# A change to a kernel

A Trainium2 kernel in raw Bass. Each change is traced through the code before it is run; then its result is given, and at the end why.

## The inputs

From the reference program:

~~~python
kernel_name = 'mk_seq_postln_d1_jaxref_r4_864b27'
_drawn_inputs = setup_inputs
def setup_inputs(seed: int=0):
    np.random.seed(seed)
    _w = jnp.asarray
    def _L0_attn_setup():
        import jax, jax.numpy as jnp
        import numpy as np
        B, L, DM = (4, 512, 256)
        key = jax.random.key(seed)
        ks = jax.random.split(key, 13)
        n = lambda k, shape, s=1.0: jax.random.normal(k, shape, dtype=jnp.float32) * s
        W_SCALE = 0.02
        K_SCALE = 0.02
        return {'u': n(ks[0], (B, L, DM)), 'Wq': n(ks[1], (DM, DM), W_SCALE), 'bq': n(ks[2], (DM,), W_SCALE), 'Wk': n(ks[3], (DM, DM), W_SCALE), 'bk': n(ks[4], (DM,), W_SCALE), 'Wv': n(ks[5], (DM, DM), W_SCALE), 'bv': n(ks[6], (DM,), W_SCALE), 'k_kernel': n(ks[7], (DM, L), K_SCALE), 'k_D': n(ks[8], (DM,)), 'ssm_kernel': n(ks[9], (DM, L), K_SCALE), 'D': n(ks[10], (DM,)), 'Wo': n(ks[11], (DM, DM), W_SCALE), 'bo': n(ks[12], (DM,), W_SCALE)}
    _L0_attn_in = _L0_attn_setup()
    def _L0_ffn_setup():
        import jax, jax.numpy as jnp
        import numpy as np
        import math
        BETA = 0.9
        THRESHOLD = 1.0
        NUM_STEPS = 5
        ALPHA = 2.0
        @jax.custom_vjp
        def spike_fn(u):
            return (u > 0).astype(u.dtype)
        def _spike_fwd(u):
            return (spike_fn(u), u)
        def _spike_bwd(u, g):
            s = jnp.pi / 2.0 * ALPHA * u
            return (g * (ALPHA / 2.0) / (1.0 + s * s),)
        spike_fn.defvjp(_spike_fwd, _spike_bwd)
        key = jax.random.key(seed)
        k1, k2, k3 = jax.random.split(key, 3)
        n_embd = 256
        x = jax.random.normal(k1, (4, 512, n_embd), dtype=jnp.float32)
        W_fc = jax.random.normal(k2, (4 * n_embd, n_embd), dtype=jnp.float32) / math.sqrt(n_embd)
        W_proj = jax.random.normal(k3, (n_embd, 4 * n_embd), dtype=jnp.float32) / math.sqrt(4 * n_embd)
        return {'x': x, 'W_fc': W_fc, 'W_proj': W_proj}
    _L0_ffn_in = _L0_ffn_setup()
    _d = {'L0_attn_u': _L0_attn_in['u'], 'L0_attn_Wq': _L0_attn_in['Wq'], 'L0_attn_bq': _L0_attn_in['bq'], 'L0_attn_Wk': _L0_attn_in['Wk'], 'L0_attn_bk': _L0_attn_in['bk'], 'L0_attn_Wv': _L0_attn_in['Wv'], 'L0_attn_bv': _L0_attn_in['bv'], 'L0_attn_k_kernel': _L0_attn_in['k_kernel'], 'L0_attn_k_D': _L0_attn_in['k_D'], 'L0_attn_ssm_kernel': _L0_attn_in['ssm_kernel'], 'L0_attn_D': _L0_attn_in['D'], 'L0_attn_Wo': _L0_attn_in['Wo'], 'L0_attn_bo': _L0_attn_in['bo'], 'L0_ffn_W_fc': _L0_ffn_in['W_fc'], 'L0_ffn_W_proj': _L0_ffn_in['W_proj']}
    _x0 = _d['L0_attn_u']
    _d['L0_attn_u'] = jax.random.normal(jax.random.fold_in(jax.random.key(seed), 1), (16, 512, 256), dtype=_x0.dtype)
    del _x0
    return _d
def setup_inputs(seed=0):
    import zlib
    import numpy as np
    out = dict(_drawn_inputs(seed))
    spreads = {}
    factors = {'L0_attn_bq': 8.0,
     'L0_attn_bk': 8.0,
     'L0_attn_bv': 8.0,
     'L0_attn_k_kernel': 5.25,
     'L0_attn_k_D': 2.704,
     'L0_attn_ssm_kernel': 5.227}
    for name, (base, spread) in spreads.items():
        noise = np.random.default_rng([zlib.crc32(name.encode()), seed]).standard_normal(out[name].shape)
        drawn = base * np.exp(spread * noise) if base else spread * noise
        out[name] = jnp.asarray(drawn.astype(out[name].dtype))
    for name, factor in factors.items():
        out[name] = (out[name] * factor).astype(out[name].dtype)
    return out
~~~

## The kernel

This version passes the check below. Parts that the changes do not touch are left out, as marked.

~~~python
from contextlib import ExitStack
import concourse.bass as bass
from concourse import mybir
ALU = mybir.AluOpType
ACT = mybir.ActivationFunctionType
F32 = mybir.dt.float32
F16 = mybir.dt.float16
BF16 = mybir.dt.bfloat16
I32 = mybir.dt.int32
AX = mybir.AxisListType
P = 128
B, L, D, F = 16, 512, 256, 1024
NI = L // P
DT = D // P
FT = F // P
TOK = B * L
COL = NI * B
CH = 32
NC = D // CH
G = 8
GPC = CH // G
NG = D // G
HG = G // 2
HP = P // 2
QP = P // 4
ROWS = P + D * 2 * L
NCOPY = 16
SLICE = G * 2 * L
AHEAD = 8
NKP = 2 * AHEAD
NU = 8
UP = TOK // NU
BOTH = 4
PIECES = 2
EPS = 1e-5
X1S = 2.0 ** 10
cW, cK1, cK2, cF, cP, cH, cLK, cLV, cBK, cBV, cL1 = range(11)
NST = 11
# ... lines 39 to 41 left out
    def spikes(bits):
        y = np.array(bits, np.int32).view(np.float32)
        mem, n = np.float32(0.0), 0
        for _ in range(5):
            reset = one if mem > one else np.float32(0.0)
            mem = np.float32(np.float32(np.float32(beta * mem) + y) - reset)
            n += bool(mem > one)
        return n
# ... lines 50 to 60 left out
def build(nc, uT, u, wcat, wk_n, wv_n, bias, bo, k1, k2, kd1, kd2, woT, wfT, wpT, out):
    theta = spike_thresholds()
    STAIRS = 2 * len(theta)
    w16_dram = nc.dram_tensor("w16_dram", [P, NC, 2, DT * 3 * CH], F16, kind="Internal").ap()
    ksplit_dram = nc.dram_tensor("ksplit_dram", [2, D * 2 * L], F16, kind="Internal").ap()
    kpad_dram = nc.dram_tensor("kpad_dram", [2, NCOPY, ROWS], F16, kind="Internal").ap()
    with ExitStack() as ctx:
        def sb(name, shape, dt):
            return ctx.enter_context(nc.sbuf_tensor(name, shape, dt))
        def sem(name):
            return ctx.enter_context(nc.semaphore(name))
        qy = sb("qy", [P, D * COL], F32)
        ident = sb("ident", [P, P], F32)
        ident16 = sb("ident16", [P, P], BF16)
        part_max = sb("part_max", [P, 16], F32)
        all_max = sb("all_max", [P, 16], F32)
        u_maxima = sb("u_maxima", [P, NU + 2], F32)
        u_max = sb("u_max", [P, 1], F32)
        data_max = sb("data_max", [P, 4], F32)
        w_scale = sb("w_scale", [P, 6], F32)
        w_unscale = sb("w_unscale", [P, 6], F32)
        d_scale = sb("d_scale", [P, 3], F32)
        d_unscale = sb("d_unscale", [P, 3], F32)
        relu_scale = sb("relu_scale", [P, 1], F32)
        scratch = sb("scratch", [P, 16], F32)
        read_factor = sb("read_factor", [P, 8], F32)
        stair_at = sb("stair_at", [P, 8], F32)
        cell = sb("cell", [P, 2], F32)
        eps = sb("eps", [P, NI], F32)
        half_neg = sb("half_neg", [P, NI], F32)
        KB = 256
        arena = sb("arena", [P, 628 * KB // 4], F32)
        at = [0]
        def part(kb, dt, pattern=None, **dims):
            a = arena[:, int(at[0]):int(at[0] + kb * KB)]
            at[0] += kb * KB
            if dt != F32:
                a = a.bitcast(dt)
            return a.rearrange(pattern, **dims) if pattern else a
# ... lines 100 to 111 left out
        T = part(8 * 8, F16, "p (k c a n) -> p k c a n", k=8, c=HG, a=2)
        step_st = k16[:, 0, 0:P]
        at[0] = 0
        w16 = part(6, F16, "p (c a x) -> p c a x", c=NC, a=2)
        at[0] = t_at + 4 * 8 * KB
        k_st = part(8, F32, "p (c t n) -> p c t n", c=2, t=DT)
        ksplit = part(8, F16, "p (c t a n) -> p c t a n", c=2, t=DT, a=2)
        w_st = part(6, F32, "p (c x) -> p c x", c=NC)
        wn_st = part(4, F32, "p (c t n) -> p c t n", c=2, t=DT)
        kd_st = part(0.25, F32)[:, 0:2 * DT].rearrange("p (c t) -> p c t", c=2)
        at[0] = 0
        wf16 = part(8, F16, "p (a t n) -> p a t n", a=2, t=DT)
        wp16 = part(8, F16, "p (a t n) -> p a t n", a=2, t=FT)
        spread_max = part(0.5, F32)
        at[0] = 20 * KB
        stage_at = at[0]
        wf_st = part(8, F32, "p (t n) -> p t n", t=DT)
        wp_st = part(8, F32, "p (t n) -> p t n", t=FT)
        at[0] = stage_at
        h_square = part(8, F32, "p (r n) -> p r n", r=4)
        h16 = part(16, F16, "p (a f n) -> p a f n", a=2, f=FT)
        yT = part(4, F32, "p (t n) -> p t n", t=DT)
        wo = part(2, F32, "p (t n) -> p t n", t=DT)
        bo_b = part(1, F32)
        sum1 = part(4, F32, "p (i n) -> p i n", i=NI)
        u_bo = part(8, F32, "p (r i n) -> p r i n", r=2, i=NI)
# ... lines 138 to 149 left out
        ps = ctx.enter_context(nc.psum_tensor("ps", [P, 8, 512], F32))
        PA = ps[:, 0:4, :]
        PAS = (PA, ps[:, 4:8, :])
        PC1 = ps[:, 4:6, :]
        PC2 = ps[:, 6:8, :]
        PT = ps[:, 0:2, :]
        PW = ps[:, 2:4, :]
        PN = PW.rearrange("p a (i n) -> p (a i) n", n=D)
        PH = ps[:, 4:6, :]
        PD = ps[:, 6:8, :]
        ld_k, ld_w, ld_b, ld_wf, ld_wp, ld_wo = (sem(n) for n in ("ld_k", "ld_w", "ld_b", "ld_wf", "ld_wp", "ld_wo"))
        ld_u = [sem(f"ld_u{n}") for n in range(NU)]
        id_zero, id_done, part_max_done, all_max_done = (
            sem(n) for n in ("id_zero", "id_done", "part_max_done", "all_max_done"))
        u_maxima_done, u_max_done, scales1, scale_u, scales2 = (
            sem(n) for n in ("u_maxima_done", "u_max_done", "scales1", "scale_u", "scales2"))
        part_max2_done, turned2, spread2, all_max2_done, scales3 = (
            sem(n) for n in ("part_max2_done", "turned2", "spread2", "all_max2_done", "scales3"))
        all_max2_read = sem("all_max2_read")
        vlink = sem("vlink")
        w_scaled, w_hi, w_lo, f_hi, f_lo = (sem(n) for n in ("w_scaled", "w_hi", "w_lo", "f_hi", "f_lo"))
        u_hi, u_lo, u_scaled, u_lo_pool = (sem(n) for n in ("u_hi", "u_lo", "u_scaled", "u_lo_pool"))
        kpad_zero, kpad_hi, kpad_lo, kpad_head, ksplit_out, w16_out = (
            sem(n) for n in ("kpad_zero", "kpad_hi", "kpad_lo", "kpad_head", "ksplit_out", "w16_out"))
        kpad_out = [sem(f"kpad_out{n}") for n in range(NKP)]
        t_in = [sem(f"t_in{n}") for n in range(4)]
        t2_in = [sem(f"t2_in{n}") for n in range(4)]
        t2_zero = sem("t2_zero")
        t_zero, c1_masked, c2_masked, c2_copied = (
            sem(n) for n in ("t_zero", "c1_masked", "c2_masked", "c2_copied"))
# ... lines 180 to 196 left out
            sem(n) for n in ("x_turned", "x_hi", "x_lo", "up_done", "relu_ready"))
        square_ready, h_hi, h_lo, down_done, stair, counts_turned = (
            sem(n) for n in ("square_ready", "h_hi", "h_lo", "down_done", "stair", "counts_turned"))
        stored = [sem(f"stored{n}") for n in range(2)]
        block = ctx.enter_context(nc.Block())
        GC = G * COL
        u_st = qy[:, :].rearrange("p (t n) -> p t n", t=DT)
        y_by_token = qy[:, :].rearrange("p (d i b) -> p i d b", d=D, i=NI)
        POOL_PIECES = (5, 7)
        def quarter_of(a, quarter):
            return a.rearrange("p (m b) -> p m b", b=B)[:, :, 4 * quarter:4 * quarter + 4]
        def dense(a):
            return a.rearrange("p (m b) -> p m b", b=4)
        def group_in(buf, s):
            nth = s % GPC
            return buf[:, :, nth] if s % PAIR < GPC else buf[:, nth]
        def keys_of(s):
            return group_in(kbuf, s).rearrange("p q (m b) -> p q m b", b=4)
        def by_quarter(a):
            return a.rearrange("p (m q b) -> p q m b", q=GPC, b=4)
        def windows1_of(s, half):
            return T[:, s % 2 * 2 + half]
        def windows2_of(s, half):
            return T[:, 4 + s % 2 * 2 + half].rearrange("p (t c) a n -> p t (c a) n", t=2)
        def shifted(windows):
            t = windows.rearrange("p c a n -> p (c a) n")
            return t[HP:P, :, HP:L], t[0:HP, :, 0:L - HP]
        def widened(windows, n):
            return windows[n:2 * n, :, :, n:L], windows[0:n, :, :, 0:L - n]
        PAIR = 2 * GPC
        def phase1(eng, step):
            with eng.Fori(0, NC // 2 - 1) as pair:
                for s in range(PAIR):
                    step(s, pair * PAIR, True)
            last = (NC // 2 - 1) * PAIR
            for s in range(PAIR):
                step(s, last, s < GPC)
        @block.sync
        def _(sp):
            for c, k in enumerate((k1, k2)):
                sp.dma_start(k_st[:, c], k.rearrange("(t p) n -> p t n", p=P)).then_inc(ld_k, 16)
            sp.dma_start(w_st, wcat).then_inc(ld_w, 16)
            for c, w in enumerate((wk_n, wv_n)):
                sp.dma_start(wn_st[:, c], w.rearrange("(t p) n -> p t n", p=P)).then_inc(ld_w, 16)
            for n in range(NU):
                sp.dma_start(u_st[:, :, n * UP:(n + 1) * UP],
                             uT.rearrange("(t p) n -> p t n", p=P)[:, :, n * UP:(n + 1) * UP]).then_inc(ld_u[n], 16)
            def spread(g):
                at, n = g * SLICE, SLICE // 16
                for conv in range(2):
                    src = ksplit_dram[conv, at:at + SLICE].rearrange("(r n) -> r n", n=n)
                    dst = kpad_dram[conv, :, P + at:P + at + SLICE].rearrange("k (r n) -> r k n", n=n)
                    sp.dma_start(dst, src.unsqueeze(1).to_broadcast([16, NCOPY, n])).then_inc(kpad_out[g % NKP], 16)
            def load_windows(conv, half, g):
                row = HG * 2 * L
# ... lines 252 to 260 left out
                else:
                    for n in range(PIECES):
                        sp.dma_start(windows1_of(g, half)[0:HP, n * c:(n + 1) * c].rearrange("p c a n -> p (c a n)"),
                                     bass.AP(first.tensor, first.offset + n * run,
                                             [[ROWS - HP // NCOPY, NCOPY], [-1, HP // NCOPY], [1, run]])
                                     ).then_inc(t_in[g % 2 * 2 + half], 16)
            def load_w(chunk, dst, done):
                sp.dma_start(dst.rearrange("p a t x -> p (a t x)"),
                             w16_dram[:, chunk:chunk + 1].rearrange("p c a x -> p (c a x)")).then_inc(done, 16)
            sp.wait_ge(w16_out, 16)
            load_w(0, wcur, ld_wcur)
# ... lines 272 to 283 left out
            def load_windows2(g, half):
                if g >= 2:
                    sp.wait_ge(c2_half, 2 * (g - 2) + half + 1)
                load_windows(1, half, g)
            for half in range(2):
                load_windows2(1, half)
            def load_u(b, r):
                sp.dma_start(u_bo[:, r], u[bass.ds(b * NI, NI)].rearrange("i p n -> p i n")).then_inc(ld_u_seq[r], 16)
            for s in range(NG):
                chunk = s // GPC + 2
# ... lines 294 to 314 left out
            def store(b, r):
                sp.wait_ge(out_ready, b + 1)
                sp.dma_start(out[bass.ds(b * NI, NI)].rearrange("i p n -> p i n"), out_buf[:, r]).then_inc(stored[r], 16)
            def next_u(b, r):
                sp.wait_ge(sum1_ready, b - 1)
                load_u(b, r)
# ... lines 321 to 334 left out
        def _(act):
            for c, d in enumerate((kd1, kd2)):
                act.dma_start(kd_st[:, c], d.rearrange("(t p) -> p t", p=P),
                              allow_slow_non_contiguous=True).then_inc(ld_k, 16)
            act.dma_start(bias_b.rearrange("p c s d -> p (c s d)"), bias.partition_broadcast(P)).then_inc(ld_b, 16)
            def as_pairs(dst, src):
                return dst.bitcast(F32), src.bitcast(F32)
            act.wait_ge(id_done, 2)
            nc.scalar.activation(*as_pairs(causal, step_st), ACT.Copy).then_inc(causal_done, 1)
            act.wait_ge(scales1, 1)
            nc.scalar.activation(w_st, w_st, ACT.Copy, scale=w_scale[:, cW:cW + 1]).then_inc(w_scaled, 1)
            act.wait_ge(w_scaled, 1)
            nc.scalar.activation(w16[:, :, 0], w_st, ACT.Copy).then_inc(w_hi, 1)
            for c in range(2):
                nc.scalar.activation(k_st[:, c], k_st[:, c], ACT.Copy,
                                     scale=w_scale[:, cK1 + c:cK1 + c + 1]).then_inc(w_scaled, 1)
            for c in range(2):
                act.wait_ge(w_scaled, c + 2)
                nc.scalar.activation(ksplit[:, c, :, 0], k_st[:, c], ACT.Copy).then_inc(kpad_hi, 1)
            act.wait_ge(w_lo, 1)
            act.wait_ge(w_hi, 1)
# ... lines 356 to 371 left out
            def k_part(g):
                act.wait_ge(keys_read, GPC * (g // GPC + 1))
                if g >= 1:
                    act.wait_ge(c1_half, 2 * (g - 1) + 2)
                nc.scalar.activation(by_quarter(k16[:, 0]), keys_of(g), ACT.Copy).then_inc(k_hi, 1)
            def copy_windows(s, g, half):
                act.wait_ge(c1_masked, 2 * g + half + 1)
                nc.scalar.activation(*as_pairs(*shifted(windows1_of(s, half))), ACT.Copy).then_inc(c1_copied[half], 1)
            def copy_windows2(g, half):
                act.wait_ge(c2_widened, 2 * g + half + 1)
                nc.scalar.activation(*as_pairs(*widened(windows2_of(g, half), HP)), ACT.Copy).then_inc(c2_copied, 1)
            def step(s, g):
                if g + 1 < NG:
                    k_part(g + 1)
                act.wait_ge(kv_ready, g + 1)
                nc.scalar.activation(kv16[:, s % 2, 0], kv, ACT.Copy).then_inc(kv_hi, 1)
                if 0 < g < NG - 1:
                    copy_windows(s + 1, g + 1, 0)
                if 0 < g < NG - GPC - 1:
                    copy_windows(s + 1, g + 1, 1)
                for half in range(2):
                    copy_windows2(g, half)
# ... lines 394 to 400 left out
            def y_turn(i):
                act.wait_ge(y_turned, i + 1)
                nc.scalar.activation(yT, PT, ACT.Copy).then_inc(yT_ready, 1)
            def norm(half, i, r):
                src, dst = (sum1, x1[:, r]) if half == 0 else (x2, out_buf[:, r])
                act.wait_ge((shift1_ready, shift2_ready)[half], i + 1)
                for j in range(NI):
                    last = nc.scalar.activation(dst[:, j], src[:, j], ACT.Identity, bias=neg_mean[:, half, j:j + 1],
                                                scale=inv_root[:, half, j:j + 1])
                last.then_inc((x1_ready, out_ready)[half], 1)
            def x_turn(i, r):
                act.wait_ge(x_turned, i + 1)
                nc.scalar.activation(x16[:, r, 0], PT, ACT.Copy, scale=X1S).then_inc(x_hi, 1)
            def hidden_relu(i, f):
                act.wait_ge(up_done, i * FT + f + 1)
                if not isinstance(i, int) or i >= 1:
                    act.wait_ge(square_ready, i * FT + f - FT + 1)
                nc.scalar.activation(relu_h[:, f], PH[:, f % 2], ACT.Relu, scale=read_factor[:, 4:5]).then_inc(relu_ready, 1)
            def hidden_hi(i, f):
                act.wait_ge(square_ready, i * FT + f + 1)
                nc.scalar.activation(h16[:, 0, f], h_square[:, f % 4], ACT.Copy).then_inc(h_hi, 1)
            HI_LAG = 3
# ... lines 423 to 463 left out
        def _(pool):
            nc.gpsimd.memset(ident[:, :], 0.0).then_inc(id_zero, 1)
            nc.gpsimd.memset(zeros, 0.0).then_inc(kpad_zero, 1)
            nc.gpsimd.memset(step_st, 1.0).then_inc(id_zero, 1)
            nc.gpsimd.memset(half_neg[:, :], -0.5).then_inc(id_zero, 1)
            nc.gpsimd.memset(eps[:, :], EPS).then_inc(id_zero, 1)
            pool.wait_ge(id_zero, 4)
            nc.gpsimd.affine_select(out=ident[:, :], in_=ident[:, :], compare_op=ALU.not_equal, fill=1.0,
                                    base=0, pattern=[[-1, P]], channel_multiplier=1).then_inc(id_done, 1)
            nc.gpsimd.affine_select(out=step_st, in_=step_st, compare_op=ALU.is_ge, fill=0.0,
                                    base=0, pattern=[[1, P]], channel_multiplier=-1).then_inc(id_done, 1)
            pool.wait_ge(id_done, 1)
            nc.gpsimd.tensor_copy(ident16[:, :], ident[:, :]).then_inc(id_done, 1)
            pool.wait_ge(part_max_done, 1)
            nc.gpsimd.partition_all_reduce(all_max[:, 0:NST], part_max[:, 0:NST], P, bass.bass_isa.ReduceOp.max
                                           ).then_inc(all_max_done, 1)
            pool.wait_ge(w_hi, 1)
            nc.gpsimd.tensor_tensor(w16[:, :, 1], w_st, w16[:, :, 0], ALU.subtract).then_inc(w_lo, 1)
            for c in range(2):
                pool.wait_ge(kpad_hi, c + 1)
                nc.gpsimd.tensor_tensor(ksplit[:, c, :, 1], k_st[:, c], ksplit[:, c, :, 0], ALU.subtract
                                        ).then_inc(kpad_lo, 1)
            pool.wait_ge(u_maxima_done, 1)
            nc.gpsimd.partition_all_reduce(u_max[:, :], u_maxima[:, NU:NU + 1], P, bass.bass_isa.ReduceOp.max
                                           ).then_inc(u_max_done, 1)
            def k_part(s, g):
                pool.wait_ge(k_hi, g + 1)
                nc.gpsimd.tensor_tensor(by_quarter(k16[:, 1]), keys_of(s), by_quarter(k16[:, 0]),
                                        ALU.subtract).then_inc(k_lo, 1)
            def step(s, base, more):
                if not (isinstance(base, int) and base + s == NG - 1):
                    k_part(s + 1, base + s + 1)
                pool.wait_ge(kv_hi, base + s + 1)
                nc.gpsimd.tensor_tensor(kv16[:, s % 2, 1], kv, kv16[:, s % 2, 0], ALU.subtract).then_inc(kv_lo, 1)
            def split_u(n):
                pool.wait_ge(u_hi, n + 1)
                cols = slice(n * UP, (n + 1) * UP)
                nc.gpsimd.tensor_tensor(u16[:, 1, :, cols], u_st[:, :, cols], u16[:, 0, :, cols], ALU.subtract
                                        ).then_inc(u_lo_pool, 1)
# ... lines 503 to 506 left out
            def gather(i, r):
                if not isinstance(i, int) or i >= 2:
                    pool.wait_ge(y_turned, i - 1)
                nc.gpsimd.tensor_copy(y_seq[:, r], y_by_token[:, :, :, bass.ds(i, 1)].rearrange("p i d b -> p i (d b)")
                                      ).then_inc(y_seq_ready, 1)
            def add_bo(i, r, nth):
                pool.wait_ge(ld_u_seq[r], 16 * nth)
                nc.gpsimd.tensor_tensor(u_bo[:, r], u_bo[:, r],
                                        bo_b[:, 0:D].unsqueeze(1).to_broadcast([P, NI, D]), ALU.add
                                        ).then_inc(u_bo_ready, 1)
            def h_part(i, f):
                pool.wait_ge(h_hi, i * FT + f + 1)
                nc.gpsimd.tensor_tensor(h16[:, 1, f], h_square[:, f % 4], h16[:, 0, f], ALU.subtract).then_inc(h_lo, 1)
            def root(half, i):
                pool.wait_ge((moments1_ready, moments2_ready)[half], i + 1)
                nc.gpsimd.tensor_tensor(var_eps[:, half], mean_var[:, half, :, 1], eps[:, :], ALU.add
                                        ).then_inc(var_eps_ready[half], 1)
                pool.wait_ge(var_eps_ready[half], i + 1)
                nc.gpsimd.tensor_tensor(inv_root[:, half], var_eps[:, half], half_neg[:, :], ALU.pow
                                        ).then_inc((root1_ready, root2_ready)[half], 1)
            pool.wait_ge(ld_wo, 32)
            add_bo(0, 0, 1)
            add_bo(1, 1, 1)
            pool.wait_ge(y_ready, NG)
            gather(1, 1)
            gather(2, 0)
            root(0, 0)
            def body(i, r, nth, left, first=False):
                if left:
                    root(0, i + 1)
                for f in range(FT):
                    h_part(i, f)
                if not first:
                    root(1, i - 1)
                if left > 1:
                    add_bo(i + 2, r, nth)
                if left > 2:
                    gather(i + 3, 1 - r)
# ... lines 545 to 553 left out
        def _(pe):
            def project(quarter, n, banks=PA, before=0):
# ... lines 556 to 568 left out
                last.then_inc(proj, 1)
            def convolve(half, out, data, taps, done):
                for c in range(HG):
                    ch = half * HG + c
                    k = 0
                    for delta in range(NI):
                        cols = (NI - delta) * B
                        for tp, xp in ((0, 0), (0, 1), (1, 0)):
                            last = nc.tensor.matmul(out[:, ch * COL + delta * B:(ch + 1) * COL],
                                                    taps(c, tp)[:, delta * P:(delta + 1) * P],
                                                    data[:, xp, ch * COL:ch * COL + cols],
                                                    start=(k == 0), stop=(k == 3 * NI - 1))
                            k += 1
                last.then_inc(done, 1)
            pe.wait_ge(ld_wcur, 16)
            for quarter in range(GPC):
                pieces = (quarter + 1) * NU // GPC
                by_pool = sum(n < pieces for n in POOL_PIECES)
                pe.wait_ge(u_lo, pieces - by_pool)
                if by_pool:
                    pe.wait_ge(u_lo_pool, by_pool)
                project(quarter, quarter, PAS[quarter % 2], 1)
            def conv1(s, g):
                pe.wait_ge(k_lo, g + 1)
                if not isinstance(g, int) or g >= 2:
                    pe.wait_ge(kv_ready, g - 1)
                for half in range(2):
                    pe.wait_ge(c1_copied[half], g + 1)
                    convolve(half, PC1[:, s % 2], k16, lambda c, a: windows1_of(s, half)[:, c, a], c1_half)
            def conv2(s, g):
                pe.wait_ge(kv_lo, g + 1)
                if not isinstance(g, int) or g >= 2:
                    pe.wait_ge(y_ready, g - 1)
                for half in range(2):
                    pe.wait_ge(c2_copied, 2 * g + half + 1)
                    convolve(half, PC2[:, s % 2], kv16[:, s % 2], lambda c, a: windows2_of(s, half)[:, c // 2, c % 2 * 2 + a],
                             c2_half)
            def step(g):
                if g < NG - GPC:
                    if g % GPC == 0:
                        pe.wait_ge(wcur_ready, 2 * (g // GPC + 1))
                    project(g % GPC, g + GPC, PA, int(g == 0))
                if g == 0:
                    pe.wait_ge(proj_read, GPC)
                conv1(g, g)
                if g:
                    conv2(g - 1, g - 1)
            def pair_of_steps(nth):
                g = FIRST + 2 * nth
                with pe.If(nth < (NG - GPC - FIRST) // 2):
                    with pe.If(nth % 2 == 0):
                        pe.wait_ge(wcur_ready, nth + FIRST // 2 + 2)
                        project(0, g + GPC)
                    with pe.Else():
# ... lines 623 to 632 left out
            FIRST = GPC
# ... lines 634 to 637 left out
            conv2(NG - 1, NG - 1)
            pe.wait_ge(id_done, 3)
            pe.wait_ge(part_max2_done, 1)
            nc.tensor.transpose(ps[0:3, 0, 0:P], part_max[:, cF:cF + 3], ident[:, :]).then_inc(turned2, 1)
            pe.wait_ge(spread2, 1)
            nc.tensor.transpose(ps[:, 1, 0:3], spread_max[0:3, :], ident[0:3, 0:3]).then_inc(all_max2_done, 1)
            def turn(src, done):
                for i in range(NI):
                    for t in range(DT):
                        last = nc.tensor.transpose(PT[:, t, i * P:(i + 1) * P], src[:, i, t * P:(t + 1) * P],
                                                   ident[:, :])
                last.then_inc(done, 1)
            def turn_y(i, r):
                if isinstance(i, int) and i == 0:
                    pe.wait_ge(y_first_ready, 2)
                else:
                    pe.wait_ge(y_seq_ready, i)
                if not isinstance(i, int) or i >= 2:
                    pe.wait_ge(x_lo, i - 1)
                    pe.wait_ge(x_hi, i - 1)
                turn(y_seq[:, r], y_turned)
# ... lines 659 to 672 left out
            def turn_x(i, r, y_before=True):
                pe.wait_ge(x1_ready, i + 1)
                if y_before:
                    pe.wait_ge(yT_ready, i + 2)
                turn(x1[:, r], x_turned)
# ... lines 678 to 690 left out
            def down_part(t, f, h, w, first, last):
                return nc.tensor.matmul(PD[:, t], wp16[:, w, f, t * P:(t + 1) * P], h16[:, h, f], start=first, stop=last)
# ... lines 693 to 707 left out
            def down_second(part):
                for f in range(BOTH, FT) if part == 0 else range(FT):
                    for h, w in ((0, 0), (0, 1)) if part == 0 else ((1, 0),):
                        last = down_part(1, f, h, w, False, f == FT - 1 and h == 1)
                if part:
                    last.then_inc(down_done, 1)
            def turn_counts(i, left):
                pe.wait_ge(stair, i * STAIRS + STAIRS)
                if left:
                    pe.wait_ge(sum1_ready, i + 3)
                for j in range(NI):
                    for t in range(DT):
                        last = nc.tensor.matmul(PN[:, j, t * P:(t + 1) * P], spike_count[:, t * L + j * P:t * L + (j + 1) * P],
                                                ident16[:, :], start=True, stop=True)
                last.then_inc(counts_turned, 1)
# ... lines 723 to 756 left out
        def _(dve):
            links = [0]
            def link(ins):
                links[0] += 1
                ins.then_inc(vlink, 1)
                dve.wait_ge(vlink, links[0])
            def pow2(dst, inv, src, tmp):
                link(nc.vector.tensor_scalar(tmp, src, 1e-12, None, ALU.max))
                link(nc.vector.tensor_scalar(tmp.bitcast(I32), tmp.bitcast(I32), 0x7F800000, None, ALU.bitwise_and))
                link(nc.vector.tensor_scalar(dst.bitcast(I32), tmp.bitcast(I32), -1.0, float(268 << 23),
                                             ALU.mult, ALU.add))
                link(nc.vector.tensor_scalar(inv.bitcast(I32), dst.bitcast(I32), -1.0, float(254 << 23),
                                             ALU.mult, ALU.add))
            nc.vector.memset(T[HP:P, 0:4].rearrange("p k c a n -> p (k c a) n")[:, :, 0:HP], 0.0).then_inc(t_zero, 1)
            link(nc.vector.memset(part_max[:, :], 0.0))
            dve.wait_ge(ld_k, 64)
            for c in range(2):
                tap0 = k_st[:, c, :, 0:1].rearrange("p t o -> p (t o)")
                link(nc.vector.tensor_tensor(tap0, tap0, kd_st[:, c], ALU.add))
            def max_abs(dst, src, axis=AX.XY):
                link(nc.vector.tensor_reduce(dst, src, axis, ALU.max, apply_absolute_value=True))
            def max_of_row_sums(col, src, n):
                link(nc.vector.tensor_reduce(scratch[:, 0:n], src, AX.X, ALU.add, apply_absolute_value=True))
                max_abs(part_max[:, col:col + 1], scratch[:, 0:n], AX.X)
            for c in range(2):
                max_abs(part_max[:, cK1 + c:cK1 + c + 1], k_st[:, c])
            max_of_row_sums(cL1, k_st[:, 0], DT)
            dve.wait_ge(ld_w, 48)
            max_abs(part_max[:, cW:cW + 1], w_st)
            max_of_row_sums(cLK, wn_st[:, 0], DT)
            max_of_row_sums(cLV, wn_st[:, 1], DT)
            dve.wait_ge(ld_b, 16)
            for col, s in ((cBK, 0), (cBV, 1)):
                max_abs(part_max[:, col:col + 1], bias_b[:, :, s])
            dve.wait_ge(vlink, links[0])
            nc.vector.tensor_copy(part_max[:, NST:NST + 1], part_max[:, 0:1]).then_inc(part_max_done, 1)
            dve.wait_ge(all_max_done, 1)
            pow2(w_scale[:, 0:3], w_unscale[:, 0:3], all_max[:, 0:3], scratch[:, 0:3])
            nc.vector.memset(part_max[:, cF:cF + 3], 0.0).then_inc(scales1, 1)
            for n in range(NU):
                dve.wait_ge(ld_u[n], 16)
                max_abs(u_maxima[:, n:n + 1], u_st[:, :, n * UP:(n + 1) * UP])
            nc.vector.tensor_reduce(u_maxima[:, NU:NU + 1], u_maxima[:, 0:NU], AX.X, ALU.max).then_inc(u_maxima_done, 1)
            dve.wait_ge(u_max_done, 1)
            pow2(d_scale[:, 0:1], d_unscale[:, 0:1], u_max[:, :], scratch[:, 0:1])
            nc.vector.memset(cell[:, 0:1], 0.0).then_inc(scale_u, 1)
            link(nc.vector.tensor_scalar(scratch[:, 0:1], u_max[:, :], all_max[:, cLV:cLV + 1], all_max[:, cBV:cBV + 1],
                                         ALU.mult, ALU.add))
            link(nc.vector.tensor_scalar(data_max[:, 1:2], u_max[:, :], all_max[:, cLK:cLK + 1], all_max[:, cBK:cBK + 1],
                                         ALU.mult, ALU.add))
            link(nc.vector.tensor_scalar(data_max[:, 2:3], data_max[:, 1:2], all_max[:, cL1:cL1 + 1], scratch[:, 0:1],
                                         ALU.mult, ALU.mult))
            pow2(d_scale[:, 1:3], d_unscale[:, 1:3], data_max[:, 1:3], scratch[:, 1:3])
            uw = read_factor[:, 1:2]
            link(nc.vector.tensor_tensor(uw, d_unscale[:, 0:1], w_unscale[:, cW:cW + 1], ALU.mult))
            nc.vector.tensor_tensor(read_factor[:, 0:1], uw, d_scale[:, 1:2], ALU.mult)
            link(nc.vector.tensor_scalar(scratch[:, 0:1], d_scale[:, 2:3], d_unscale[:, 1:2], w_unscale[:, cK1:cK1 + 1], ALU.mult, ALU.mult))
# ... lines 814 to 821 left out
            def split_u(n):
                dve.wait_ge(u_hi, n + 1)
                cols = slice(n * UP, (n + 1) * UP)
                nc.vector.scalar_tensor_tensor(u16[:, 1, :, cols], u_st[:, :, cols], d_scale[:, 0:1], u16[:, 0, :, cols],
                                               ALU.mult, ALU.subtract).then_inc(u_lo, 1)
            def tiles_of(banks, s):
                return banks.rearrange("p i (b x) -> p x (i b)", b=4)[:, s * CH:(s + 1) * CH]
            def bias_of(chunk, s):
                b = bias_b[:, bass.ds(chunk, 1), s].rearrange("p c d -> p (c d)")
                return b.to_broadcast([P, CH, NI * 4])
            def read_scaled(s, buf, quarter, r, chunk, banks):
                src, factor, bias_s = tiles_of(banks, s), read_factor[:, 2 * s:2 * s + 1], bias_of(chunk, s)
                if r == 0:
                    return nc.vector.scalar_tensor_tensor(buf[:, quarter].rearrange("p b (d m) -> p (b d) m", d=G),
                                                          src, factor, bias_s, ALU.mult, ALU.add)
                for n in range(GPC):
                    some = slice(n * G, (n + 1) * G)
                    last = nc.vector.scalar_tensor_tensor(buf[:, n, quarter].rearrange("p (d m) -> p d m", d=G),
                                                          src[:, some], factor, bias_s[:, some], ALU.mult, ALU.add)
                return last
            def read_keys_queries(quarter, r, n, chunk, banks=PA):
                dve.wait_ge(proj, n + 1)
                read_scaled(0, kbuf, quarter, r, chunk, banks).then_inc(keys_read, 1)
                dst = quarter_of(qy[:, bass.ds(chunk * CH * COL, CH * COL)], quarter)
                nc.vector.tensor_tensor(dst.rearrange("p (d i) b -> p d i b", i=NI),
                                        tiles_of(banks, 2).rearrange("p d (i b) -> p d i b", b=4),
                                        bias_of(chunk, 2).rearrange("p d (i b) -> p d i b", b=4), ALU.add)
            def read_values(quarter, r, chunk, banks=PA):
                read_scaled(1, vbuf, quarter, r, chunk, banks).then_inc(proj_read, 1)
                if quarter == GPC - 1 and chunk + 1 < NC:
                    dve.wait_ge(ld_wnext, 16 * (chunk + 1))
                    nc.vector.tensor_copy(wcur, wnext).then_inc(wcur_ready, 2)
            def read_projection(quarter, r, n, chunk, banks=PA):
                read_keys_queries(quarter, r, n, chunk, banks)
                read_values(quarter, r, chunk, banks)
            def mask(conv, s, g, half):
                if conv == 0:
                    dve.wait_ge(t_in[s % 2 * 2 + half], 8 * PIECES * (g - s % 2) + 16 * PIECES)
                else:
                    dve.wait_ge(t2_in[s % 2 * 2 + half], 8 * (g - s % 2) + 16)
                if conv:
                    tri, all_taps = windows2_of(g, half)[0:QP, :, :, 0:QP], causal[0:QP, 0:QP]
                    all_taps = all_taps.unsqueeze(1).unsqueeze(1).to_broadcast([QP, 2, HG, QP])
                else:
                    tri = windows1_of(s, half)[0:HP].rearrange("p c a n -> p (c a) n")[:, :, 0:HP]
                    all_taps = causal[0:HP, 0:HP].unsqueeze(1).to_broadcast([HP, 2 * HG, HP])
                nc.vector.tensor_tensor(tri, tri, all_taps, ALU.mult).then_inc((c1_masked, c2_masked)[conv], 1)
            def windows1(s, g):
                for half in range(2):
                    mask(0, s, g, half)
                if isinstance(g, int) and g >= NG - GPC:
                    dve.wait_ge(c1_masked, 2 * g + 2)
                    if g == NG - GPC:
                        dve.wait_ge(c1_copied[1], g)
                    nc.vector.tensor_copy(*shifted(windows1_of(s, 1))).then_inc(c1_copied[1], 1)
            def windows2(g):
                if g == 0:
                    dve.wait_ge(t2_zero, 2)
                def widen(half):
                    dve.wait_ge(c2_masked, 2 * g + half + 1)
                    nc.vector.tensor_copy(*widened(windows2_of(g, half), QP)).then_inc(c2_widened, 1)
                for half in range(2):
                    mask(1, g, g, half)
                for half in range(2):
                    widen(half)
# ... lines 887 to 899 left out
            windows1(1, 1)
            dve.wait_ge(u_lo, NU - len(POOL_PIECES))
            dve.wait_ge(u_lo_pool, len(POOL_PIECES))
            dve.wait_ge(w16_out, 16)
# ... lines 904 to 906 left out
            def times_v(s, g, n):
                dve.wait_ge(c1_half, 2 * g + 2)
                dve.wait_ge(proj_read, n)
                if not isinstance(g, int) or g >= 1:
                    dve.wait_ge(kv_lo, g)
                nc.vector.tensor_tensor(by_quarter(kv), by_quarter(PC1[:, s % 2]),
                                        group_in(vbuf, s).rearrange("p q (m b) -> p q m b", b=4), ALU.mult
                                        ).then_inc(kv_ready, 1)
            def times_q(s, g):
                dve.wait_ge(c2_half, 2 * g + 2)
                q = qy[:, bass.ds(g * GC, GC)]
                nc.vector.scalar_tensor_tensor(q, PC2[:, s % 2], read_factor[:, 3:4], q, ALU.mult, ALU.mult
                                               ).then_inc(y_ready, 1)
# ... lines 920 to 952 left out
            link(nc.vector.tensor_reduce(scratch[0:3, 8:9], ps[0:3, 0, 0:P], AX.X, ALU.max))
            nc.vector.tensor_copy(spread_max[0:3, :], scratch[0:3, 8:9].to_broadcast([3, P])).then_inc(spread2, 1)
            dve.wait_ge(all_max2_done, 1)
            nc.vector.tensor_copy(all_max[:, 3:6], ps[:, 1, 0:3]).then_inc(all_max2_read, 1)
            dve.wait_ge(all_max2_read, 1)
            pow2(w_scale[:, 3:6], w_unscale[:, 3:6], all_max[:, 3:6], scratch[:, 0:3])
# ... lines 959 to 968 left out
            nc.vector.scalar_tensor_tensor(wf16[:, 1], wf_st, w_scale[:, cF:cF + 1], wf16[:, 0],
                                           ALU.mult, ALU.subtract).then_inc(f_lo, 1)
            def norm_factors(half, i, src):
                dve.wait_ge((sum1_ready, sum2_ready)[half], i + 1)
                for j in range(NI):
                    last = nc.vector.bn_stats(bn_parts[:, half, j], src[:, j])
                last.then_inc(moments[half], 1)
                dve.wait_ge(moments[half], i + 1 - (1 - half))
                nc.vector.memset(cell[:, half:half + 1], 0.0)
                for j in range(NI):
                    last = nc.vector.bn_aggr(mean_var[:, half, j], bn_parts[:, half, j])
                last.then_inc((moments1_ready, moments2_ready)[half], 1)
            def norm_shift(half, i):
                dve.wait_ge((root1_ready, root2_ready)[half], i + 1)
                nc.vector.scalar_tensor_tensor(neg_mean[:, half], mean_var[:, half, :, 0], -1.0, inv_root[:, half], ALU.mult, ALU.mult
                                               ).then_inc((shift1_ready, shift2_ready)[half], 1)
            def first_sum(i, r):
                dve.wait_ge(wo_done, i)
                dve.wait_ge(u_bo_ready, i + 1)
                if not isinstance(i, int) or i >= 1:
                    dve.wait_ge(x1_ready, i)
                nc.vector.tensor_tensor(sum1.rearrange("p i n -> p (i n)"), PW.rearrange("p a n -> p (a n)"),
                                        u_bo[:, r].rearrange("p i n -> p (i n)"), ALU.add).then_inc(sum1_ready, 1)
                norm_factors(0, i, sum1)
            def split_x(i, r):
                dve.wait_ge(x_hi, i + 1)
                nc.vector.scalar_tensor_tensor(x16[:, r, 1], PT, X1S, x16[:, r, 0], ALU.mult, ALU.subtract
                                               ).then_inc(x_lo, 1)
            def square(i, f):
                dve.wait_ge(relu_ready, i * FT + f + 1)
                if not (isinstance(i, int) and i == 0 and f < 4):
                    dve.wait_ge(h_lo, i * FT + f - 3)
                nc.vector.tensor_tensor(h_square[:, f % 4], relu_h[:, f], relu_h[:, f], ALU.mult).then_inc(square_ready, 1)
            def spikes(i, half, edges):
                dve.wait_ge(down_done, i * 2 + half + 1)
                y, c = PD[:, half], spike_count[:, half * 512:(half + 1) * 512]
                for n in edges:
                    if n == 0:
                        ins = nc.vector.tensor_scalar(c, y, stair_at[:, 0:1], None, ALU.is_gt)
                    else:
                        dve.wait_ge(stair, i * STAIRS + half * len(theta) + n)
                        ins = nc.vector.scalar_tensor_tensor(c, y, stair_at[:, n:n + 1], c, ALU.is_gt, ALU.add)
                    ins.then_inc(stair, 1)
            def second_sum(i, r, first):
                dve.wait_ge(counts_turned, i + 1)
                if not first:
                    dve.wait_ge(out_ready, i)
                nc.vector.scalar_tensor_tensor(x2.rearrange("p i n -> p (i n)"), PN.rearrange("p i n -> p (i n)"), 1.0 / len(theta),
                                               x1[:, r].rearrange("p i n -> p (i n)"), ALU.mult, ALU.add
                                               ).then_inc(sum2_ready, 1)
                norm_factors(1, i, x2)
# ... lines 1020 to 1029 left out
            last.then_inc(moments1_ready, 1)
            nc.vector.memset(cell[:, 0:1], 0.0).then_inc(sum1_ready, 1)
            norm_shift(0, 0)
            dve.wait_ge(f_hi, 2)
# ... lines 1034 to 1062 left out
def kernel(**inputs):
# ... lines 1064 to 1078 left out
    ins, args = {}, []
    for name, a in arrays.items():
        ins[f"in_{name}"] = np.ascontiguousarray(a)
        args.append(nc.dram_tensor(f"in_{name}", a.shape, mybir.dt.from_np(a.dtype), kind="ExternalInput").ap())
    args.append(nc.dram_tensor("out", (B * NI, P, D), F32, kind="ExternalOutput").ap())
# ... lines 1084 to 1087 left out
~~~

## The check

Each version is built for the chip and then run in the instruction-level simulator with its race detector on. The run must end, and the outputs must be finite and agree with the reference within bounds. A version can fail by a data race, a semaphore race, a deadlock, NaN or inf, wrong values, a read of memory that it has not written, or a refusal by the build. The simulator fills memory that was never written with NaN and refuses most reads of bytes that still belong to an earlier tile.

## Change 1, to the kernel above

~~~diff
--- before.py
+++ after.py
@@ -76,6 +76,7 @@
         all_max = sb("all_max", [P, 16], F32)
         u_maxima = sb("u_maxima", [P, NU + 2], F32)
         u_max = sb("u_max", [P, 1], F32)
+        row_sums = sb("row_sums", [P, 6], F32)
         data_max = sb("data_max", [P, 4], F32)
         w_scale = sb("w_scale", [P, 6], F32)
         w_unscale = sb("w_unscale", [P, 6], F32)
@@ -125,6 +126,10 @@
         spread_max = part(0.5, F32)
         at[0] = 20 * KB
         stage_at = at[0]
+        at[0] = 32 * KB
+        folded = part(16, F32, "p (k n) -> p k n", k=4)
+        row_junk = part(2, F32)
+        at[0] = stage_at
         wf_st = part(8, F32, "p (t n) -> p t n", t=DT)
         wp_st = part(8, F32, "p (t n) -> p t n", t=FT)
         at[0] = stage_at
@@ -167,6 +172,8 @@
             sem(n) for n in ("part_max2_done", "turned2", "spread2", "all_max2_done", "scales3"))
         all_max2_read = sem("all_max2_read")
         vlink = sem("vlink")
+        taps_ready, row_sums_done = (sem(n) for n in ("taps_ready", "row_sums_done"))
+        u_folded, turned0, spread0, max_read = (sem(n) for n in ("u_folded", "turned0", "spread0", "max_read"))
         w_scaled, w_hi, w_lo, f_hi, f_lo = (sem(n) for n in ("w_scaled", "w_hi", "w_lo", "f_hi", "f_lo"))
         u_hi, u_lo, u_scaled, u_lo_pool = (sem(n) for n in ("u_hi", "u_lo", "u_scaled", "u_lo_pool"))
         kpad_zero, kpad_hi, kpad_lo, kpad_head, ksplit_out, w16_out = (
@@ -203,6 +210,7 @@
         u_st = qy[:, :].rearrange("p (t n) -> p t n", t=DT)
         y_by_token = qy[:, :].rearrange("p (d i b) -> p i d b", d=D, i=NI)
         POOL_PIECES = (5, 7)
+        FOLDED = 4
         def quarter_of(a, quarter):
             return a.rearrange("p (m b) -> p m b", b=B)[:, :, 4 * quarter:4 * quarter + 4]
         def dense(a):
@@ -341,6 +349,14 @@
                 return dst.bitcast(F32), src.bitcast(F32)
             act.wait_ge(id_done, 2)
             nc.scalar.activation(*as_pairs(causal, step_st), ACT.Copy).then_inc(causal_done, 1)
+            def add_rows(src, size, n):
+                nc.scalar.activation(row_junk[:, 0:size], src, ACT.Abs, accum_out=row_sums[:, n:n + 1]).then_inc(row_sums_done, 1)
+            act.wait_ge(ld_w, 48)
+            for n in range(2 * DT):
+                add_rows(wn_st[:, n // DT, n % DT], D, DT + n)
+            act.wait_ge(taps_ready, 1)
+            for n in range(DT):
+                add_rows(k_st[:, 0, n], L, n)
             act.wait_ge(scales1, 1)
             nc.scalar.activation(w_st, w_st, ACT.Copy, scale=w_scale[:, cW:cW + 1]).then_inc(w_scaled, 1)
             act.wait_ge(w_scaled, 1)
@@ -474,18 +490,16 @@
                                     base=0, pattern=[[1, P]], channel_multiplier=-1).then_inc(id_done, 1)
             pool.wait_ge(id_done, 1)
             nc.gpsimd.tensor_copy(ident16[:, :], ident[:, :]).then_inc(id_done, 1)
-            pool.wait_ge(part_max_done, 1)
-            nc.gpsimd.partition_all_reduce(all_max[:, 0:NST], part_max[:, 0:NST], P, bass.bass_isa.ReduceOp.max
-                                           ).then_inc(all_max_done, 1)
+            for n in range(FOLDED):
+                pool.wait_ge(ld_u[n], 16)
+                nc.gpsimd.tensor_tensor(folded[:, n], u_st[:, 0, n * UP:(n + 1) * UP], u_st[:, 1, n * UP:(n + 1) * UP],
+                                        ALU.abs_max).then_inc(u_folded, 1)
             pool.wait_ge(w_hi, 1)
             nc.gpsimd.tensor_tensor(w16[:, :, 1], w_st, w16[:, :, 0], ALU.subtract).then_inc(w_lo, 1)
             for c in range(2):
                 pool.wait_ge(kpad_hi, c + 1)
                 nc.gpsimd.tensor_tensor(ksplit[:, c, :, 1], k_st[:, c], ksplit[:, c, :, 0], ALU.subtract
                                         ).then_inc(kpad_lo, 1)
-            pool.wait_ge(u_maxima_done, 1)
-            nc.gpsimd.partition_all_reduce(u_max[:, :], u_maxima[:, NU:NU + 1], P, bass.bass_isa.ReduceOp.max
-                                           ).then_inc(u_max_done, 1)
             def k_part(s, g):
                 pool.wait_ge(k_hi, g + 1)
                 nc.gpsimd.tensor_tensor(by_quarter(k16[:, 1]), keys_of(s), by_quarter(k16[:, 0]),
@@ -580,6 +594,16 @@
                                                     start=(k == 0), stop=(k == 3 * NI - 1))
                             k += 1
                 last.then_inc(done, 1)
+            def cross_max(src, n, nth, ready, done):
+                pe.wait_ge(ready, 1)
+                nc.tensor.transpose(ps[0:n, 6, 0:P], src, ident[:, :]).then_inc(turned0, 1)
+                pe.wait_ge(spread0, nth + 1)
+                nc.tensor.transpose(ps[:, 7, 0:n], spread_max[0:n, :], ident[0:n, 0:n]).then_inc(done, 1)
+            pe.wait_ge(id_done, 3)
+            cross_max(part_max[:, 0:NST], NST, 0, part_max_done, all_max_done)
+            pe.wait_ge(max_read, 1)
+            cross_max(u_maxima[:, NU:NU + 1], 1, 1, u_maxima_done, u_max_done)
+            pe.wait_ge(max_read, 2)
             pe.wait_ge(ld_wcur, 16)
             for quarter in range(GPC):
                 pieces = (quarter + 1) * NU // GPC
@@ -772,32 +796,45 @@
             dve.wait_ge(ld_k, 64)
             for c in range(2):
                 tap0 = k_st[:, c, :, 0:1].rearrange("p t o -> p (t o)")
-                link(nc.vector.tensor_tensor(tap0, tap0, kd_st[:, c], ALU.add))
+                ins = nc.vector.tensor_tensor(tap0, tap0, kd_st[:, c], ALU.add)
+                link(ins)
             def max_abs(dst, src, axis=AX.XY):
                 link(nc.vector.tensor_reduce(dst, src, axis, ALU.max, apply_absolute_value=True))
             def max_of_row_sums(col, src, n):
                 link(nc.vector.tensor_reduce(scratch[:, 0:n], src, AX.X, ALU.add, apply_absolute_value=True))
                 max_abs(part_max[:, col:col + 1], scratch[:, 0:n], AX.X)
+            nc.vector.memset(cell[:, 0:1], 0.0).then_inc(taps_ready, 1)
             for c in range(2):
                 max_abs(part_max[:, cK1 + c:cK1 + c + 1], k_st[:, c])
-            max_of_row_sums(cL1, k_st[:, 0], DT)
             dve.wait_ge(ld_w, 48)
             max_abs(part_max[:, cW:cW + 1], w_st)
-            max_of_row_sums(cLK, wn_st[:, 0], DT)
-            max_of_row_sums(cLV, wn_st[:, 1], DT)
+            dve.wait_ge(row_sums_done, 3 * DT)
+            for n, col in enumerate((cL1, cLK, cLV)):
+                max_abs(part_max[:, col:col + 1], row_sums[:, n * DT:(n + 1) * DT], AX.X)
             dve.wait_ge(ld_b, 16)
             for col, s in ((cBK, 0), (cBV, 1)):
                 max_abs(part_max[:, col:col + 1], bias_b[:, :, s])
             dve.wait_ge(vlink, links[0])
             nc.vector.tensor_copy(part_max[:, NST:NST + 1], part_max[:, 0:1]).then_inc(part_max_done, 1)
-            dve.wait_ge(all_max_done, 1)
+            def cross_max(n, nth, dst, done):
+                dve.wait_ge(turned0, nth + 1)
+                link(nc.vector.tensor_reduce(scratch[0:n, 8:9], ps[0:n, 6, 0:P], AX.X, ALU.max))
+                nc.vector.tensor_copy(spread_max[0:n, :], scratch[0:n, 8:9].to_broadcast([n, P])).then_inc(spread0, 1)
+                dve.wait_ge(done, 1)
+                nc.vector.tensor_copy(dst, ps[:, 7, 0:n]).then_inc(max_read, 1)
+                dve.wait_ge(max_read, nth + 1)
+            cross_max(NST, 0, all_max[:, 0:NST], all_max_done)
             pow2(w_scale[:, 0:3], w_unscale[:, 0:3], all_max[:, 0:3], scratch[:, 0:3])
             nc.vector.memset(part_max[:, cF:cF + 3], 0.0).then_inc(scales1, 1)
             for n in range(NU):
-                dve.wait_ge(ld_u[n], 16)
-                max_abs(u_maxima[:, n:n + 1], u_st[:, :, n * UP:(n + 1) * UP])
+                if n < FOLDED:
+                    dve.wait_ge(u_folded, n + 1)
+                    max_abs(u_maxima[:, n:n + 1], folded[:, n], AX.X)
+                else:
+                    dve.wait_ge(ld_u[n], 16)
+                    max_abs(u_maxima[:, n:n + 1], u_st[:, :, n * UP:(n + 1) * UP])
             nc.vector.tensor_reduce(u_maxima[:, NU:NU + 1], u_maxima[:, 0:NU], AX.X, ALU.max).then_inc(u_maxima_done, 1)
-            dve.wait_ge(u_max_done, 1)
+            cross_max(1, 1, u_max[:, :], u_max_done)
             pow2(d_scale[:, 0:1], d_unscale[:, 0:1], u_max[:, :], scratch[:, 0:1])
             nc.vector.memset(cell[:, 0:1], 0.0).then_inc(scale_u, 1)
             link(nc.vector.tensor_scalar(scratch[:, 0:1], u_max[:, :], all_max[:, cLV:cLV + 1], all_max[:, cBV:cBV + 1],
~~~

### Trace

1. The diff, hunk by hunk.
 - `row_sums` is added, [P, 6] F32.
 - Arena views `folded` (16 KiB, [P, 4, 1024]) and `row_junk` (2 KiB, 512 floats) start at 32 KiB.
 - Six semaphores are added: `taps_ready`, `row_sums_done`, `u_folded`, `turned0`, `spread0`, `max_read`. `FOLDED = 4` is added.
 - ScalarE gains six `ACT.Abs` activations with `accum_out`.
 - Pool loses both `partition_all_reduce` calls and gains four `abs_max` operations from `u_st` to `folded`.
 - PE gains `cross_max`, called twice, on PSUM banks 6 and 7, with `spread_max` as SBUF input.
 - DVE gets its half of `cross_max`, takes row sums from `row_sums`, and reads pieces 0 to 3 of u from `folded`.

2. Shapes. UP = 8192/8 = 1024. `folded` is 16*256 = 4096 floats, split k=4, so 1024 each, equal to UP. `row_junk` is 512 floats; the calls use D = 256 and L = 512, which fit. `wn_st[:, n // DT, n % DT]` for n = 0..3 gives (0,0), (0,1), (1,0), (1,1), written to `row_sums` columns 2..5. The k rows go to columns 0 and 1. DVE reads 0:2 for cL1, 2:4 for cLK and 4:6 for cLV. The mapping matches the removed `max_of_row_sums`, and all six columns are written before use.

3. Is the wait `row_sums_done >= 3 * DT` = 6 met? There are four increments for the wn rows and two for the k rows, all from ScalarE. ScalarE needs `id_done` 2 (Pool's opening operations), `ld_w` 48 (three DMAs of 16) and `taps_ready` 1. DVE raises `taps_ready` before it waits for `row_sums_done`, so there is no cycle.

4. Does ScalarE read `k_st` before tap 0 has been updated? Both adds go through `link`, which waits on `vlink` for each. The memset with `.then_inc(taps_ready, 1)` is issued after those waits. ScalarE's in-place scaling of `k_st` and `w_st` comes after `scales1`, which follows every DVE read of them. Closed by `link(ins)`.

5. The six activations overwrite `row_junk` with no wait for one another. ScalarE's queue is strict FIFO by the Trainium skill's PSUM page, nothing reads `row_junk`, and one engine does all the writing. The last value there has no consumer. What is read is `row_sums`, six distinct columns, through `row_sums_done`. An accumulator output adds the fp32 results along the free dim, so Abs gives the sum of absolute values.

6. PE round 0. `pe.wait_ge(id_done, 3)` needs two affine_selects and the ident16 copy, which make three increments, so `ident` is final. `part_max_done` rises after all linked writes of `part_max`; columns 3 to 5 hold the memset zeros. The transpose writes `ps[0:11, 6, 0:128]` and increments `turned0` to 1. DVE reduces to `scratch[0:11, 8:9]` (linked), broadcasts into `spread_max[0:11, :]`, and `spread0` becomes 1. PE transposes [11, 128] with `ident[0:11, 0:11]` into `ps[:, 7, 0:11]`, raising `all_max_done` to 1. DVE copies to `all_max[:, 0:11]`, `max_read` 1, and waits on it before `pow2`. Row j of `spread_max` is constant, so every partition gets maximum j. The result equals the all-reduce.

7. Round 1. PE waits `max_read` 1, then `u_maxima_done`, and rewrites bank 6 column range 0:128 on partition 0. DVE's bank 6 read ended before `spread0` 1. DVE waits `turned0` 2, writes `spread_max[0:1]` and raises `spread0` to 2; PE's earlier read of `spread_max` ended by `all_max_done`, which DVE awaited. PE waits `spread0 >= 2`. Bank 7 is rewritten after `max_read` 1. `u_max` is read after `max_read` 2.

8. Bank collisions with projection: quarter 1 uses `ps[:, 4:8]`. `pe.wait_ge(max_read, 2)` stands before the loop, so both DVE reads of bank 7 have completed. PE and DVE alternate strictly in banks 6 and 7.

9. Operand legality. Transposes go SBUF to PSUM in fp32, starting at partition 0, the 11 and 1 row cases included. DVE has one PSUM input per instruction. Pool touches only SBUF, as required. Whether Pool's `tensor_tensor` accepts `ALU.abs_max` is something the Trainium skill does not say. If it means max(|a|, |b|), the fold is exact, and the later reduction with absolute value gives the same maximum.

10. Pool order. It waits `ld_u[0..3]`, folds, then waits `w_hi`. `w_hi` needs `scales1`, hence PE round 0, hence `id_done` 3, which Pool raised before folding. DVE waits `u_folded` n+1 for n = 0..3, then `ld_u[4..7]`. PE's wait for `max_read` 2 comes before `ld_wcur`, and DVE reaches it without any projection. No cycle appears. The dropped DVE waits on `ld_u[0..3]` are carried through `u_folded`, and later u readers start after `scale_u`.

11. Arena bytes. `folded` and `row_junk` cover 32 to 50 KiB, and `spread_max` lies at 16 to 16.5 KiB and is now used early. The lines placing `u16`, `kbuf`, `vbuf`, `bias_b`, `zeros` and `k16` are left out. `u16` is 64 KiB ([2, 2, 8192] of F16), and the arena is 157 KiB with T taking 64. If `u16` and T do not overlap and `u16` lies before T, that leaves at most 93 KiB ahead of T; `u16` then starts at 29 KiB or lower and reaches 64 KiB or higher, so 32 to 50 KiB is inside it. `u16` needs `d_scale`, available at `scale_u`, after the last linked read of `folded`, and ScalarE's `row_junk` writes precede. For `spread_max` at 16 KiB the early occupant cannot be named. If it were `step_st`, its reader precedes the row sums on ScalarE's queue and closes through `row_sums_done`. If it were `bias_b`, values would break. This stays open as a risk.

12. Space. `qy` 65536 + arena 160768 + the printed small tensors about 1200 = 227504 bytes; with `row_sums` 24 it is 227528, below 229376 (224 KiB). The passing code already exceeds the 208 KiB that is usable with the scratch reserved, so that reserve is evidently not what binds here. Small-tensor rounding to 32 bytes would add only about 200 bytes. Any tensor in the left-out lines is unknown, but the growth is tiny.

13. `scratch[:, 8:9]` is separate from the `scratch[:, 0:3]` used by `pow2`, and the broadcast read of round 0 ends before round 1 writes, through `all_max_done`. `cell[:, 0:1]` is never read in the printed lines.

14. Weighing: no printed line gives a fault. The riskiest new access is the early use of `spread_max` and `folded` in the shared arena, closed for `folded` by `scale_u` following the linked reductions. The PSUM hand-off closes at `pe.wait_ge(max_read, 2)`. Remaining doubts are Pool's acceptance of `abs_max` and the unseen occupant at 16 KiB. The forecast is a pass.

Verdict before the run: it passes the check (chance of passing: 75 in 100).

### Result

The version was refused by the build.

~~~text
AssertionError: tensor_tensor on nc.gpsimd: abs_max with in0 dt.float32, in1 dt.float32 and out dt.float32 has no Pool-engine datapath: with a floating-point out the Pool engine runs only pow, or add, subtract and mult on floating-point inputs (neuron-cc: NCC_IBIR766 "the Pool engine only supports pow/add/subtract/mult for float TensorTensor", or NCC_IXCG966 / NCC_IXCG083 when in0 is a 32- or 64-bit integer); use nc.vector.tensor_tensor
  line 1121, in kernel: build(nc, *args)
  line 479, in build: @block.gpsimd
  line 495, in _: nc.gpsimd.tensor_tensor(folded[:, n], u_st[:, 0, n * UP:(n + 1) * UP], u_st[:, 1, n * UP:(n + 1) * UP],
~~~

## Trying a fix

The message refuses `abs_max` on `nc.gpsimd` because, with a floating-point out, the Pool engine runs only pow, add, subtract and mult; all three operands here are float32. Its line 495 is the fold into `folded[:, n]`, which the change added. Steps 9 and 14 left this as a doubt. A repair has to supply maxima 0 to 3 of `u_maxima` without a `tensor_tensor` maximum on Pool. VectorE can reduce both rows of a piece in one `max_abs`, as pieces 4 to 7 already do. Folding there first would add four instructions and save no reduction instruction. So only the fold goes, with its view, count and semaphore; the ScalarE row sums and both `cross_max` rounds stay. Pool's other printed `tensor_tensor` calls use subtract, add or pow.

~~~diff
--- before.py
+++ after.py
@@ -127,6 +127,5 @@
         at[0] = 20 * KB
         stage_at = at[0]
-        at[0] = 32 * KB
-        folded = part(16, F32, "p (k n) -> p k n", k=4)
+        at[0] = 48 * KB
         row_junk = part(2, F32)
         at[0] = stage_at
@@ -174,5 +173,5 @@
         vlink = sem("vlink")
         taps_ready, row_sums_done = (sem(n) for n in ("taps_ready", "row_sums_done"))
-        u_folded, turned0, spread0, max_read = (sem(n) for n in ("u_folded", "turned0", "spread0", "max_read"))
+        turned0, spread0, max_read = (sem(n) for n in ("turned0", "spread0", "max_read"))
         w_scaled, w_hi, w_lo, f_hi, f_lo = (sem(n) for n in ("w_scaled", "w_hi", "w_lo", "f_hi", "f_lo"))
         u_hi, u_lo, u_scaled, u_lo_pool = (sem(n) for n in ("u_hi", "u_lo", "u_scaled", "u_lo_pool"))
@@ -211,5 +210,4 @@
         y_by_token = qy[:, :].rearrange("p (d i b) -> p i d b", d=D, i=NI)
         POOL_PIECES = (5, 7)
-        FOLDED = 4
         def quarter_of(a, quarter):
             return a.rearrange("p (m b) -> p m b", b=B)[:, :, 4 * quarter:4 * quarter + 4]
@@ -491,8 +489,4 @@
             pool.wait_ge(id_done, 1)
             nc.gpsimd.tensor_copy(ident16[:, :], ident[:, :]).then_inc(id_done, 1)
-            for n in range(FOLDED):
-                pool.wait_ge(ld_u[n], 16)
-                nc.gpsimd.tensor_tensor(folded[:, n], u_st[:, 0, n * UP:(n + 1) * UP], u_st[:, 1, n * UP:(n + 1) * UP],
-                                        ALU.abs_max).then_inc(u_folded, 1)
             pool.wait_ge(w_hi, 1)
             nc.gpsimd.tensor_tensor(w16[:, :, 1], w_st, w16[:, :, 0], ALU.subtract).then_inc(w_lo, 1)
@@ -828,10 +822,6 @@
             nc.vector.memset(part_max[:, cF:cF + 3], 0.0).then_inc(scales1, 1)
             for n in range(NU):
-                if n < FOLDED:
-                    dve.wait_ge(u_folded, n + 1)
-                    max_abs(u_maxima[:, n:n + 1], folded[:, n], AX.X)
-                else:
-                    dve.wait_ge(ld_u[n], 16)
-                    max_abs(u_maxima[:, n:n + 1], u_st[:, :, n * UP:(n + 1) * UP])
+                dve.wait_ge(ld_u[n], 16)
+                max_abs(u_maxima[:, n:n + 1], u_st[:, :, n * UP:(n + 1) * UP])
             nc.vector.tensor_reduce(u_maxima[:, NU:NU + 1], u_maxima[:, 0:NU], AX.X, ALU.max).then_inc(u_maxima_done, 1)
             cross_max(1, 1, u_max[:, :], u_max_done)
~~~

No `abs_max` remains on Pool, and all eight pieces are reduced after their own `ld_u` wait, as in the passing kernel. `row_junk` keeps its bytes at 48 to 50 KiB, and one semaphore fewer is used. The refusal came while Pool's block was being built, so later blocks may hide a second fault. The early occupant of `spread_max` at 16 KiB remains unseen. A pass is still likelier than not. Chance of passing: 70 in 100.

The patched version failed with a data race.

~~~text
RaceCondition: Single-core race (core 0)
WRITE(arena) without proper synchronization with prior op WRITE(arena) which is Activation instruction #5, but this WRITE is only synchronized with Activation instructions through #0.
Prior Instruction I-569 : ACT Activation wait:S[ld_w]>=48 out=[dt.float32@arena_set+12288:[[40192, 128], [1, 256]], dt.float32@row_sums_set+2:[[6, 128], [1, 1]]] in=[dt.float32@arena_set+37632:[[40192, 128], [1, 256]], 0, 1, 0] func=ActivationFunctionType.Abs  update:S[row_sums_done]++1
Current Instruction I-570 : ACT Activation out=[dt.float32@arena_set+12288:[[40192, 128], [1, 256]], dt.float32@row_sums_set+3:[[6, 128], [1, 1]]] in=[dt.float32@arena_set+37888:[[40192, 128], [1, 256]], 0, 1, 0] func=ActivationFunctionType.Abs  update:S[row_sums_done]++1
  F
~~~

### A second try, on top of the first

The first fault is gone: the build now completes, and a data race that the refusal hid shows. Both instructions are ScalarE's `ACT.Abs` activations writing `arena` from word 12288, 256 words per partition: 12288 * 4 bytes is 48 KiB, `row_junk`. I-569 puts its sum in column 2 of `row_sums`, I-570 in column 3, so they are `add_rows` calls 0 and 1. No wait stands between them: the second write is synchronized only through activation #0, while the first is #5. Step 5 wrongly took FIFO order for completion. Each later call has to await the one before it. The two tap rows repeat the slip, so one running count covers all six calls: `row_sums_done` already rises once per activation, and separate buffers would take more space.

~~~diff
--- before.py
+++ after.py
@@ -348,12 +348,14 @@
             act.wait_ge(id_done, 2)
             nc.scalar.activation(*as_pairs(causal, step_st), ACT.Copy).then_inc(causal_done, 1)
-            def add_rows(src, size, n):
+            def add_rows(src, size, n, before):
+                if before:
+                    act.wait_ge(row_sums_done, before)
                 nc.scalar.activation(row_junk[:, 0:size], src, ACT.Abs, accum_out=row_sums[:, n:n + 1]).then_inc(row_sums_done, 1)
             act.wait_ge(ld_w, 48)
             for n in range(2 * DT):
-                add_rows(wn_st[:, n // DT, n % DT], D, DT + n)
+                add_rows(wn_st[:, n // DT, n % DT], D, DT + n, n)
             act.wait_ge(taps_ready, 1)
             for n in range(DT):
-                add_rows(k_st[:, 0, n], L, n)
+                add_rows(k_st[:, 0, n], L, n, 2 * DT + n)
             act.wait_ge(scales1, 1)
             nc.scalar.activation(w_st, w_st, ACT.Copy, scale=w_scale[:, cW:cW + 1]).then_inc(w_scaled, 1)
~~~

The calls wait for counts 0 to 5 in issue order, and each count is raised by the activation just before, so writes to `row_junk` are ordered and no wait can block itself. VectorE's wait for 6 is unchanged. The `cross_max` rewrites of banks 6 and 7, `scratch` and `spread_max` are each preceded by a wait that follows the last reader. The unseen early use of the bytes at 16 KiB remains the main risk. Chance of passing: 77 in 100.

The patched version passed the check.

The run confirms that the patched version builds, runs without a race and agrees with the reference; it was not run on a chip. Both patches were needed for that: without the second, the race stood. The patches cure the faults for the check. Of the six `add_rows` calls only the last five wait, for counts 1 to 5: the first passes 0 as `before` and emits no wait. Nothing printed reads `row_junk`, so the second patch orders writes whose order decides no output. It gives up Pool's share of the u maxima and any overlap between the six row-sum activations. The printed lines show no other place to mend.

## Why change 1 failed

The rule that decides the build comes from the message: Pool's `tensor_tensor` has no datapath for `abs_max` with a floating-point output. The limit is on that instruction, not on every maximum on Pool: the kernel before the change took float32 maxima across partitions there with `partition_all_reduce`. The absolute maximum of each piece of u was VectorE's `tensor_reduce`, so no `tensor_tensor` maximum was needed.

The second fault has its own rule. The race detector wants an order between two ScalarE writes to the same bytes, and issue order on that engine is not completion. The Trainium skill's VectorE page likewise warns that nearby instructions of one engine are not fenced by their queue, though its cases are reads after writes. Before the change neither `row_junk` nor its writers existed: `max_of_row_sums` ran on VectorE through `link`, which waits for each instruction.

On a chip. The build refuses this version, so no program exists and nothing reaches a chip.

The trace in hindsight. Step 9 reached the right operation and then went on to what it would mean; step 14 forecast a pass with the doubt open. Its statement that "no printed line gives a fault" is false: the `abs_max` call and the unordered `add_rows` calls were both printed. The printed Pool `tensor_tensor` calls of the kernel before the change use `ALU.subtract`, `ALU.add` and `ALU.pow` only. Among them `abs_max` was a new operation on that engine and deserved the first doubt, but step 14 ranked the reuse of the arena above it.

Step 5 is false where it lets strict FIFO close the writes to `row_junk`. It is right that no value depends on them, but the check orders writes as well as reads. The kernel already showed the needed form: `act.wait_ge(w_scaled, 1)` stands between two ScalarE instructions on the same bytes.

The early use of the bytes at 16 KiB, left open in step 11, raised no objection in the passing run.

To carry over. When a change gives Pool a tensor_tensor with an ALU operation new to that engine, check the operation together with its dtypes: with a floating-point output only pow, or add, subtract and mult on floating-point inputs, are accepted. When two ScalarE instructions write the same scratch bytes, see that a wait which follows the earlier one's completion, or an explicit drain, stands before the later one, even if nothing reads those bytes; writes to separate bytes need none.
